# Splitting the one-hot construction for the small-table lookups between VectorE and ScalarE, with the dense and bias preparation and the table loads reordered around it

A Trainium2 kernel in raw Bass, reviewed for correctness before it was run.

## The reference

~~~python
import numpy as np
import jax
import jax.numpy as jnp
def _softmax(x, axis=-1):
    return jax.nn.softmax(x, axis=axis)
def _gelu(x):
    return jax.nn.gelu(x, approximate=True)
def _silu(x):
    return jax.nn.silu(x)
def _sigmoid(x):
    return jax.nn.sigmoid(x)
def _layernorm(x, axis=-1, eps=1e-05):
    m = jnp.mean(x, axis=axis, keepdims=True)
    v = jnp.var(x, axis=axis, keepdims=True)
    return (x - m) / jnp.sqrt(v + eps)
def _scatter_add(tgt, idx, src, axis=0):
    return tgt.at[idx].add(src)
def _segment_sum(src, seg, n):
    return jax.ops.segment_sum(src, seg, n)
kernel_name = 'mk_dlrm_tower_d1_rec_r8_993cc0'
def setup_inputs(seed: int=0):
    np.random.seed(seed)
    _w = jnp.asarray
    def _rec_inputs():
        import jax
        import jax.numpy as jnp
        _tk = jax.random.key(seed)
        ids = jnp.stack([jax.random.randint(jax.random.fold_in(_tk, 200 + f), (512,), 0, v, jnp.int32) for f, v in enumerate([1000, 1250, 125000, 1250, 1250, 1000, 12500, 1250, 12500, 12500, 12500, 1000, 1250, 1250, 1250, 12500, 1000, 1000, 1250, 1000, 1000, 1000, 1250, 12500, 12500, 1000])], axis=1)
        tbl_0 = 0.05 * jax.random.normal(jax.random.fold_in(_tk, 500 + 0), (1000, 128), jnp.float32)
        tbl_1 = 0.05 * jax.random.normal(jax.random.fold_in(_tk, 500 + 1), (1250, 128), jnp.float32)
        tbl_2 = 0.05 * jax.random.normal(jax.random.fold_in(_tk, 500 + 2), (125000, 128), jnp.float32)
        tbl_3 = 0.05 * jax.random.normal(jax.random.fold_in(_tk, 500 + 3), (1250, 128), jnp.float32)
        tbl_4 = 0.05 * jax.random.normal(jax.random.fold_in(_tk, 500 + 4), (1250, 128), jnp.float32)
        tbl_5 = 0.05 * jax.random.normal(jax.random.fold_in(_tk, 500 + 5), (1000, 128), jnp.float32)
        tbl_6 = 0.05 * jax.random.normal(jax.random.fold_in(_tk, 500 + 6), (12500, 128), jnp.float32)
        tbl_7 = 0.05 * jax.random.normal(jax.random.fold_in(_tk, 500 + 7), (1250, 128), jnp.float32)
        tbl_8 = 0.05 * jax.random.normal(jax.random.fold_in(_tk, 500 + 8), (12500, 128), jnp.float32)
        tbl_9 = 0.05 * jax.random.normal(jax.random.fold_in(_tk, 500 + 9), (12500, 128), jnp.float32)
        tbl_10 = 0.05 * jax.random.normal(jax.random.fold_in(_tk, 500 + 10), (12500, 128), jnp.float32)
        tbl_11 = 0.05 * jax.random.normal(jax.random.fold_in(_tk, 500 + 11), (1000, 128), jnp.float32)
        tbl_12 = 0.05 * jax.random.normal(jax.random.fold_in(_tk, 500 + 12), (1250, 128), jnp.float32)
        tbl_13 = 0.05 * jax.random.normal(jax.random.fold_in(_tk, 500 + 13), (1250, 128), jnp.float32)
        tbl_14 = 0.05 * jax.random.normal(jax.random.fold_in(_tk, 500 + 14), (1250, 128), jnp.float32)
        tbl_15 = 0.05 * jax.random.normal(jax.random.fold_in(_tk, 500 + 15), (12500, 128), jnp.float32)
        tbl_16 = 0.05 * jax.random.normal(jax.random.fold_in(_tk, 500 + 16), (1000, 128), jnp.float32)
        tbl_17 = 0.05 * jax.random.normal(jax.random.fold_in(_tk, 500 + 17), (1000, 128), jnp.float32)
        tbl_18 = 0.05 * jax.random.normal(jax.random.fold_in(_tk, 500 + 18), (1250, 128), jnp.float32)
        tbl_19 = 0.05 * jax.random.normal(jax.random.fold_in(_tk, 500 + 19), (1000, 128), jnp.float32)
        tbl_20 = 0.05 * jax.random.normal(jax.random.fold_in(_tk, 500 + 20), (1000, 128), jnp.float32)
        tbl_21 = 0.05 * jax.random.normal(jax.random.fold_in(_tk, 500 + 21), (1000, 128), jnp.float32)
        tbl_22 = 0.05 * jax.random.normal(jax.random.fold_in(_tk, 500 + 22), (1250, 128), jnp.float32)
        tbl_23 = 0.05 * jax.random.normal(jax.random.fold_in(_tk, 500 + 23), (12500, 128), jnp.float32)
        tbl_24 = 0.05 * jax.random.normal(jax.random.fold_in(_tk, 500 + 24), (12500, 128), jnp.float32)
        tbl_25 = 0.05 * jax.random.normal(jax.random.fold_in(_tk, 500 + 25), (1000, 128), jnp.float32)
        _rk = jax.random.fold_in(_tk, 7)
        r_dense_features = -0.000520686 + 1.00062 * jax.random.normal(jax.random.fold_in(_rk, 101), (512, 128), jnp.float32)
        W_top1 = 0.0405887 * jax.random.normal(jax.random.fold_in(_tk, 801), (607, 512), jnp.float32)
        W_top2 = 0.0441942 * jax.random.normal(jax.random.fold_in(_tk, 802), (512, 256), jnp.float32)
        W_top3 = 0.0625 * jax.random.normal(jax.random.fold_in(_tk, 803), (256, 1), jnp.float32)
        b_top1 = jnp.zeros((512,), jnp.float32)
        b_top2 = jnp.zeros((256,), jnp.float32)
        return (r_dense_features, ids, tbl_0, tbl_1, tbl_2, tbl_3, tbl_4, tbl_5, tbl_6, tbl_7, tbl_8, tbl_9, tbl_10, tbl_11, tbl_12, tbl_13, tbl_14, tbl_15, tbl_16, tbl_17, tbl_18, tbl_19, tbl_20, tbl_21, tbl_22, tbl_23, tbl_24, tbl_25, W_top1, b_top1, W_top2, b_top2, W_top3)
    r_dense_features, ids, tbl_0, tbl_1, tbl_2, tbl_3, tbl_4, tbl_5, tbl_6, tbl_7, tbl_8, tbl_9, tbl_10, tbl_11, tbl_12, tbl_13, tbl_14, tbl_15, tbl_16, tbl_17, tbl_18, tbl_19, tbl_20, tbl_21, tbl_22, tbl_23, tbl_24, tbl_25, W_top1, b_top1, W_top2, b_top2, W_top3 = _rec_inputs()
    def _L0_rec_setup():
        import jax, jax.numpy as jnp
        import numpy as np
        F = 26
        N = F + 1
        _TRIU_I, _TRIU_J = np.triu_indices(N, k=1)
        key = jax.random.key(seed)
        k1, k2 = jax.random.split(key)
        B, D = (2048, 128)
        dense_features = jax.random.normal(k1, (B, D), dtype=jnp.float32)
        sparse_features = jax.random.normal(k2, (B, F, D), dtype=jnp.float32)
        return {'dense_features': dense_features, 'sparse_features': sparse_features}
    _L0_rec_all = _L0_rec_setup()
    _L0_rec_in = {k: v for k, v in _L0_rec_all.items() if k in ()}
    del _L0_rec_all
    return {'r_dense_features': r_dense_features, 'ids': ids, 'tbl_0': tbl_0, 'tbl_1': tbl_1, 'tbl_2': tbl_2, 'tbl_3': tbl_3, 'tbl_4': tbl_4, 'tbl_5': tbl_5, 'tbl_6': tbl_6, 'tbl_7': tbl_7, 'tbl_8': tbl_8, 'tbl_9': tbl_9, 'tbl_10': tbl_10, 'tbl_11': tbl_11, 'tbl_12': tbl_12, 'tbl_13': tbl_13, 'tbl_14': tbl_14, 'tbl_15': tbl_15, 'tbl_16': tbl_16, 'tbl_17': tbl_17, 'tbl_18': tbl_18, 'tbl_19': tbl_19, 'tbl_20': tbl_20, 'tbl_21': tbl_21, 'tbl_22': tbl_22, 'tbl_23': tbl_23, 'tbl_24': tbl_24, 'tbl_25': tbl_25, 'W_top1': W_top1, 'b_top1': b_top1, 'W_top2': W_top2, 'b_top2': b_top2, 'W_top3': W_top3}
def reference(r_dense_features, ids, tbl_0, tbl_1, tbl_2, tbl_3, tbl_4, tbl_5, tbl_6, tbl_7, tbl_8, tbl_9, tbl_10, tbl_11, tbl_12, tbl_13, tbl_14, tbl_15, tbl_16, tbl_17, tbl_18, tbl_19, tbl_20, tbl_21, tbl_22, tbl_23, tbl_24, tbl_25, W_top1, b_top1, W_top2, b_top2, W_top3):
    import jax
    import jax.numpy as jnp
    def _L0_rec_ref(dense_features, sparse_features):
        import jax, jax.numpy as jnp
        import numpy as np
        F = 26
        N = F + 1
        _TRIU_I, _TRIU_J = np.triu_indices(N, k=1)
        combined = jnp.concatenate([dense_features[:, None, :], sparse_features], axis=1)
        interactions = jnp.einsum('bnd,bmd->bnm', combined, combined)
        interactions_flat = interactions[:, _TRIU_I, _TRIU_J]
        return jnp.concatenate([dense_features, interactions_flat], axis=1)
    e = jnp.stack([tbl_0[ids[:, 0]], tbl_1[ids[:, 1]], tbl_2[ids[:, 2]], tbl_3[ids[:, 3]], tbl_4[ids[:, 4]], tbl_5[ids[:, 5]], tbl_6[ids[:, 6]], tbl_7[ids[:, 7]], tbl_8[ids[:, 8]], tbl_9[ids[:, 9]], tbl_10[ids[:, 10]], tbl_11[ids[:, 11]], tbl_12[ids[:, 12]], tbl_13[ids[:, 13]], tbl_14[ids[:, 14]], tbl_15[ids[:, 15]], tbl_16[ids[:, 16]], tbl_17[ids[:, 17]], tbl_18[ids[:, 18]], tbl_19[ids[:, 19]], tbl_20[ids[:, 20]], tbl_21[ids[:, 21]], tbl_22[ids[:, 22]], tbl_23[ids[:, 23]], tbl_24[ids[:, 24]], tbl_25[ids[:, 25]]], axis=1)
    z = _L0_rec_ref(r_dense_features, e)
    z = z.reshape(z.shape[0], -1)
    h = jnp.concatenate([z, r_dense_features], axis=1)
    h = jnp.maximum(h @ W_top1 + b_top1, 0.0)
    h = jnp.maximum(h @ W_top2 + b_top2, 0.0)
    y = h @ W_top3
    return y
_drawn_inputs = setup_inputs
def setup_inputs(seed=0):
    import zlib
    import numpy as np
    out = dict(_drawn_inputs(seed))
    spreads = {'b_top1': (0.0, 0.1), 'b_top2': (0.0, 0.1)}
    factors = {}
    for name, (base, spread) in spreads.items():
        noise = np.random.default_rng([zlib.crc32(name.encode()), seed]).standard_normal(out[name].shape)
        drawn = base * np.exp(spread * noise) if base else spread * noise
        out[name] = jnp.asarray(drawn.astype(out[name].dtype))
    for name, factor in factors.items():
        out[name] = (out[name] * factor).astype(out[name].dtype)
    return out
~~~

## The kernel before

This version passed the check below.

~~~python
from contextlib import ExitStack
import concourse.bass as bass
from concourse import mybir
F32 = mybir.dt.float32
F32R = mybir.dt.float32r
I32 = mybir.dt.int32
ALU = mybir.AluOpType
ACT = mybir.ActivationFunctionType
P = 128
LOOKUP = [0, 16, 17, 19, 20, 21, 25]
BANK = 512
SLOTS = 32
PACK = P // SLOTS
NCH = 3
WARM = 14
def chunk_blocks(n_features):
    blocks, at = [], 0
    for c in range(0, n_features - 1, NCH):
        blocks.append((c, c + 1, at, n_features - 1 - c))
        at += n_features - 1 - c
    return blocks, at
def gather_groups(n_tables):
    groups = []
    for f in range(n_tables):
        if f in LOOKUP:
            continue
        if groups and groups[-1][-1] == f - 1 and len(groups[-1]) < BANK // P:
            groups[-1].append(f)
        else:
            groups.append([f])
    return sorted(groups, key=lambda g: -len(g))
def steps(tiles, groups, lookups, gram_banks, spread_banks):
    order = []
    for o in range(lookups):
        order.append(("lookup", 0, o))
        if 1 <= o <= groups:
            order.append(("group", 0, o - 1))
    order += [("group", 0, g) for g in range(lookups - 1, groups)]
    for t in range(tiles):
        last = t == tiles - 1
        if t and not last:
            order += [("layer2", t - 1, m) for m in range(2)]
        order += [("gram", t, q) for q in range(gram_banks // 2)]
        if t and not last:
            order.append(("layer3", t - 1, 0))
        order += [("gram", t, q) for q in range(gram_banks // 2, gram_banks)]
        if not last:
            order.append(("dense", t, 0))
        order += [("spread", t, b) for b in range(spread_banks)]
        if not last:
            order += [("group", t + 1, 0), ("group", t + 1, 1)]
        order += [("pairs", t, h) for h in range(2)]
        if not last:
            order.append(("group", t + 1, 2))
        order += [("layer1", t, h) for h in range(2)]
        if t + 1 < tiles - 1:
            order += [("group", t + 1, g) for g in range(3, groups)]
        elif not last:
            order += [("group", t + 1, g) for g in range(3, groups - 2)]
            order += [("layer2", t, m) for m in range(2)] + [("group", t + 1, groups - 2)]
            order += [("layer3", t, 0), ("dense", t + 1, 0), ("group", t + 1, groups - 1)]
    order += [("layer2", tiles - 1, m) for m in range(2)] + [("layer3", tiles - 1, 0)]
    return order
def build(nc, dense, ids, lookup_ids, tables, W1, W1_pairs, b1, W2, b2, W3, out):
    B, D = dense.shape
    NF = len(tables)
    N = NF + 1
    TILES = B // P
    PACKS = P // PACK
    PAIRS = N * (N - 1) // 2
    BLOCKS, CH = chunk_blocks(N)
    H1, H2 = W1.shape[1], W2.shape[1]
    K1, K2 = H1 // P, H2 // P
    GROUPS = gather_groups(NF)
    NG = len(GROUPS)
    GATHERED = [f for g in GROUPS for f in g]
    COL = {f: i for i, f in enumerate(GATHERED)}
    NL = len(LOOKUP)
    ROWS = tables[LOOKUP[0]].shape[0]
    RCH = -(-ROWS // P)
    RP = ROWS // RCH
    WORK = 4
    RING = 3
    CBANK = BANK // P
    GB = PACKS // CBANK
    BANKS_OF_BLOCKS = [[0, 7], [1, 6], [2, 5, 8], [3, 4]]
    STEPS = steps(TILES, NG, NL, GB, len(BANKS_OF_BLOCKS))
    COPIED_BY = {"gram": ["VA"] * GB, "spread": ["V", "A"] * 2, "pairs": ["V", "A"], "layer2": ["V", "A"],
                 "layer3": ["A"]}
    work = [(what, t, i) for what, t, i in STEPS if what in COPIED_BY]
    NC = K1 + K2 + K2
    assert N % NCH == 0 and CH <= P and K1 == 4 and RP * RCH == ROWS and PACKS == SLOTS and K2 == 2
    with ExitStack() as ctx:
        def sb(name, shape, dt):
            return ctx.enter_context(nc.sbuf_tensor(name, shape, dt))
        def banks(name, n):
            return [ctx.enter_context(nc.psum_tensor(f"{name}{i}", [P, BANK], F32)) for i in range(n)]
        def sem(name):
            return ctx.enter_context(nc.semaphore(name))
        ident = sb("ident", [P, P], F32)
        idx = sb("idx", [P, TILES, NF], I32)
        emb = sb("emb", [P, 2, len(GATHERED), D], F32)
        dense_sb = sb("dense_sb", [P, TILES, D], F32)
        xt = sb("xt", [P, B, SLOTS], F32)
        dense_t = sb("dense_t", [P, B], F32)
        rowid_i = sb("rowid_i", [P, RCH], I32)
        rowid = sb("rowid", [P, RCH], F32)
        want = sb("want", [RP, RING, B], I32)
        table = sb("table", [RP, RING, RCH * D], F32)
        part = [sb(f"part{k}", [RP, RING, RCH * D], F32R) for k in range(2)]
        hot = sb("hot", [RP, RING, RCH, B], F32R)
        gram = sb("gram", [P, N, PACKS], F32)
        z = sb("z", [NCH * PACKS, PACK, CH], F32)
        zt = sb("zt", [CH, NCH, P], F32)
        w1a = sb("w1a", [P, H1], F32)
        w1z = sb("w1z", [CH, NCH, H1], F32)
        w1d = sb("w1d", [P, H1], F32)
        w2 = sb("w2", [P, K1, H2], F32)
        small = sb("small", [NC, P], F32)
        cols = sb("cols", [P, NC], F32)
        h1 = sb("h1", [P, K1, P], F32)
        h2 = sb("h2", [P, K2, P], F32)
        y = sb("y", [1, B], F32)
        tr_ps = banks("tr_ps", 2)
        work_ps = banks("work_ps", WORK)
        mm_ps = banks("mm_ps", 2)
        b1_col, b2_col, w3_col = cols[:, 0:K1], cols[:, K1:K1 + K2], cols[:, K1 + K2:NC]
        s_idx = sem("s_idx")
        s_dense = sem("s_dense")
        s_small = sem("s_small")
        s_w1 = sem("s_w1")
        s_w1z = sem("s_w1z")
        s_w2 = sem("s_w2")
        s_out = sem("s_out")
        s_want = [sem(f"s_want{o}") for o in range(NL)]
        s_table = [sem(f"s_table{o}") for o in range(NL)]
        s_emb = [[sem(f"s_emb{t}_{g}") for g in range(NG)] for t in range(TILES)]
        s_zero = sem("s_zero")
        s_ident = sem("s_ident")
        s_iota = sem("s_iota")
        s_pad = sem("s_pad")
        s_rowid = sem("s_rowid")
        s_part0 = sem("s_part0")
        s_part1 = sem("s_part1")
        s_hot = sem("s_hot")
        s_w1sum = sem("s_w1sum")
        s_zero_col = sem("s_zero_col")
        s_look = sem("s_look")
        s_lcopy = sem("s_lcopy")
        s_tr = sem("s_tr")
        s_tra = sem("s_tra")
        s_work = sem("s_work")
        s_wv = sem("s_wv")
        s_wa = sem("s_wa")
        s_l1 = sem("s_l1")
        s_h1v = sem("s_h1v")
        s_h1a = sem("s_h1a")
        FIRST = 2
        def tr_use(t, g):
            return FIRST + t * NG + g
        def use(what, t, i):
            return work.index((what, t, i))
        def work_bank(what, t, i):
            return work_ps[use(what, t, i) % WORK]
        def copies(engine, u):
            return sum(engine in COPIED_BY[what][i] for what, _, i in work[:u + 1])
        def layer1_ps(m):
            return mm_ps[m // (K1 // 2)][:, m % (K1 // 2) * P:(m % (K1 // 2) + 1) * P]
        def gram_to_sb(copy, t, q, j):
            quad = slice(j * SLOTS, (j + 1) * SLOTS)
            src = work_bank("gram", t, q)[quad, :].rearrange("p (i n) -> p i n", i=CBANK)
            return copy(gram[quad, 0:N - 1, q * CBANK:(q + 1) * CBANK].rearrange("p c i -> p i c"),
                        src[:, :, j * (N - 1):(j + 1) * (N - 1)])
        def columns_to_z(copy, t, b):
            for i, block in enumerate(BANKS_OF_BLOCKS[b]):
                _, r, at, n = BLOCKS[block]
                src = work_bank("spread", t, b)[0:NCH * PACKS, i * P:(i + 1) * P].rearrange("p (j r) -> p j r", j=PACK)
                last = copy(z[:, :, at:at + n], src[:, :, r:r + n])
            return last
        def pairs_to_zt(copy, t, h):
            n = PACK // 2
            src = work_bank("pairs", t, h)[0:CH, 0:n * NCH * PACKS]
            return copy(zt[:].rearrange("p k (q j) -> p j k q", j=PACK)[:, h * n:(h + 1) * n],
                        src.rearrange("p (j k q) -> p j k q", j=n, k=NCH))
        block = ctx.enter_context(nc.Block())
        @block.sync
        def _(sp):
            sp.dma_start(idx[:], ids.rearrange("(t p) f -> p t f", p=P)).then_inc(s_idx, 16)
            full = RP // 16 * 16
            def load_table(o):
                if o >= RING:
                    sp.wait_ge(s_part1, o - RING + 1)
                sp.dma_start(want[:, o % RING, :], lookup_ids[o].partition_broadcast(RP)).then_inc(s_want[o], 16)
                rows = tables[LOOKUP[o]].rearrange("(p c) d -> p (c d)", c=RCH)
                sp.dma_start(table[0:full, o % RING, :], rows[0:full]).then_inc(s_table[o], 16)
                sp.dma_start(table[full:RP, o % RING, :], rows[full:RP]).then_inc(s_table[o], 16)
            load_table(0)
            sp.dma_start(dense_sb[:], dense.rearrange("(t p) d -> p t d", p=P)).then_inc(s_dense, 16)
            sp.dma_start(small[0:K1, :], b1.rearrange("(k p) -> k p", p=P)).then_inc(s_small, 16)
            sp.dma_start(small[K1:K1 + K2, :], b2.rearrange("(k p) -> k p", p=P)).then_inc(s_small, 16)
            sp.dma_start(small[K1 + K2:NC, :], W3.rearrange("(k p) o -> k (p o)", p=P)).then_inc(s_small, 16)
            for o in range(1, RING):
                load_table(o)
            sp.dma_start(w1a[:], W1[0:D, :]).then_inc(s_w1, 16)
            sp.dma_start(w1d[:], W1[D + PAIRS:2 * D + PAIRS, :]).then_inc(s_w1, 16)
            sp.dma_start(w1z[:], W1_pairs.rearrange("k p n -> p k n")).then_inc(s_w1z, 16)
            sp.dma_start(w2[:], W2.rearrange("(k p) n -> p k n", p=P)).then_inc(s_w2, 16)
            for o in range(RING, NL):
                load_table(o)
            sp.wait_ge(s_wa, copies("A", len(work) - 1))
            sp.dma_start(out.rearrange("b o -> o b"), y[:]).then_inc(s_out, 16)
            sp.wait_ge(s_out, 16)
        @block.gpsimd
        def _(pool):
            nc.gpsimd.memset(ident[:], 0.0).then_inc(s_zero, 1)
            nc.gpsimd.iota(rowid_i[:], pattern=[[1, RCH]], base=0, channel_multiplier=RCH).then_inc(s_iota, 1)
            pool.wait_ge(s_zero, 1)
            nc.gpsimd.affine_select(out=ident[:], in_=ident[:], compare_op=ALU.not_equal, fill=1.0, base=0,
                                    pattern=[[-1, P]], channel_multiplier=1).then_inc(s_ident, 1)
            pool.wait_ge(s_idx, 16)
            for t in range(TILES):
                for g, group in enumerate(GROUPS):
                    if t >= 2:
                        pool.wait_ge(s_tr, tr_use(t - 2, g) + 1)
                    for f in group:
                        nc.gpsimd.indirect_dma_start(
                            out=emb[:, t % 2, COL[f], :], out_offset=None, in_=tables[f],
                            in_offset=bass.IndirectOffsetOnAxis(ap=idx[:, t, f:f + 1], axis=0),
                        ).then_inc(s_emb[t][g], 16)
        @block.tensor
        def _(pe):
            def warm():
                pe.wait_ge(s_ident, 1)
                for _ in range(WARM):
                    nc.tensor.matmul(work_ps[0][:, 0:P], ident[:], ident[:], start=True, stop=True)
            def inputs():
                pe.wait_ge(s_dense, 16)
                for t in range(TILES):
                    last = nc.tensor.transpose(tr_ps[0][:, t * P:(t + 1) * P], dense_sb[:, t, :], ident[:])
                last.then_inc(s_tr, 1)
                pe.wait_ge(s_small, 48)
                nc.tensor.transpose(tr_ps[1][:, 0:NC], small[:], ident[0:NC, 0:NC]).then_inc(s_tr, 1)
            def lookup(o):
                if o >= 2:
                    pe.wait_ge(s_lcopy, o - 1)
                for k, made in enumerate((s_part0, s_part1)):
                    pe.wait_ge(made, o + 1)
                    for c in range(RCH):
                        if k == 0:
                            pe.wait_ge(s_hot, o * RCH + c + 1)
                        last = nc.tensor.matmul(mm_ps[o % 2][:, 0:B], part[k][:, o % RING, c * D:(c + 1) * D],
                                                hot[:, o % RING, c, :], start=(c == 0 and k == 0),
                                                stop=(c == RCH - 1 and k == 1))
                last.then_inc(s_look, 1)
            def group(t, g):
                u = tr_use(t, g)
                pe.wait_ge(s_emb[t][g], 16 * len(GROUPS[g]))
                pe.wait_ge(s_tra, u - 1)
                for i, f in enumerate(GROUPS[g]):
                    last = nc.tensor.transpose(tr_ps[u % 2][:, i * P:(i + 1) * P], emb[:, t % 2, COL[f], :],
                                               ident[:])
                last.then_inc(s_tr, 1)
            def bank_free(u):
                if u >= WORK:
                    pe.wait_ge(s_wv, copies("V", u - WORK))
                    pe.wait_ge(s_wa, copies("A", u - WORK))
            def gram_bank(t, q):
                if q == 0:
                    pe.wait_ge(s_tra, tr_use(t, NG - 1) + 1)
                    pe.wait_ge(s_lcopy, NL)
                    pe.wait_ge(s_pad, 1)
                bank_free(use("gram", t, q))
                for i in range(CBANK):
                    s = t * P + (q * CBANK + i) * PACK
                    dst = work_bank("gram", t, q)[:, i * P:i * P + PACK * (N - 1)]
                    last = nc.tensor.matmul(
                        dst.rearrange("p (s n) -> p s n", s=PACK),
                        xt[:, s:s + PACK, :].rearrange("p s n -> p (s n)"), xt[:, s:s + PACK, 0:N - 1],
                        start=True, stop=True)
                last.then_inc(s_work, 1)
            def spread(t, b):
                u = use("gram", t, GB - 1)
                pe.wait_ge(s_wv, copies("V", u))
                pe.wait_ge(s_wa, copies("A", u))
                pe.wait_ge(s_zero_col, 1)
                bank_free(use("spread", t, b))
                for i, block in enumerate(BANKS_OF_BLOCKS[b]):
                    c = BLOCKS[block][0]
                    last = nc.tensor.transpose(work_bank("spread", t, b)[0:NCH * PACKS, i * P:(i + 1) * P],
                                               gram[:, c:c + NCH, :].rearrange("p c q -> p (c q)"), ident[:])
                last.then_inc(s_work, 1)
            def pairs(t, h):
                u = use("spread", t, len(BANKS_OF_BLOCKS) - 1)
                pe.wait_ge(s_wv, copies("V", u))
                pe.wait_ge(s_wa, copies("A", u))
                bank_free(use("pairs", t, h))
                for i in range(PACK // 2):
                    at = i * NCH * PACKS
                    last = nc.tensor.transpose(work_bank("pairs", t, h)[0:CH, at:at + NCH * PACKS],
                                               z[:, h * PACK // 2 + i, :], ident[0:NCH * PACKS, 0:NCH * PACKS])
                last.then_inc(s_work, 1)
            def layer1_dense(t):
                if t == 0:
                    pe.wait_ge(s_w1sum, 1)
                    pe.wait_ge(s_lcopy, NL)
                else:
                    pe.wait_ge(s_h1v, 2 * t)
                    pe.wait_ge(s_h1a, 2 * t)
                for m in range(K1):
                    nc.tensor.matmul(layer1_ps(m), w1a[:, m * P:(m + 1) * P], dense_t[:, t * P:(t + 1) * P],
                                     start=(m % (K1 // 2) == 0), stop=False, skip_group_check=True)
            def layer1_pairs(t, h):
                if t == 0:
                    pe.wait_ge(s_w1z, 16)
                u = use("pairs", t, 1)
                pe.wait_ge(s_wv, copies("V", u))
                pe.wait_ge(s_wa, copies("A", u))
                for m in range(h * K1 // 2, (h + 1) * K1 // 2):
                    for k in range(NCH):
                        last = nc.tensor.matmul(layer1_ps(m), w1z[:, k, m * P:(m + 1) * P], zt[:, k, :],
                                                start=False, stop=(k == NCH - 1), skip_group_check=True)
                last.then_inc(s_l1, 1)
            def layer2(t):
                if t == 0:
                    pe.wait_ge(s_w2, 16)
                for m in range(K2):
                    bank_free(use("layer2", t, m))
                for k in range(K1):
                    pe.wait_ge(s_h1v if k < K1 // 2 else s_h1a, 2 * t + k % (K1 // 2) + 1)
                    for m in range(K2):
                        last = nc.tensor.matmul(work_bank("layer2", t, m)[:, 0:P], w2[:, k, m * P:(m + 1) * P],
                                                h1[:, k, :], start=(k == 0), stop=(k == K1 - 1))
                        if k == K1 - 1:
                            last.then_inc(s_work, 1)
            def layer3(t):
                u = use("layer2", t, K2 - 1)
                pe.wait_ge(s_wv, copies("V", u))
                pe.wait_ge(s_wa, copies("A", u))
                bank_free(use("layer3", t, 0))
                for k in range(K2):
                    last = nc.tensor.matmul(work_bank("layer3", t, 0)[0:1, 0:P], w3_col[:, k:k + 1], h2[:, k, :],
                                            start=(k == 0), stop=(k == K2 - 1))
                last.then_inc(s_work, 1)
            warm()
            inputs()
            for what, t, i in STEPS:
                if what == "lookup":
                    lookup(i)
                elif what == "group":
                    group(t, i)
                elif what == "gram":
                    gram_bank(t, i)
                elif what == "dense":
                    layer1_dense(t)
                elif what == "spread":
                    spread(t, i)
                elif what == "pairs":
                    pairs(t, i)
                elif what == "layer1":
                    layer1_pairs(t, i)
                elif what == "layer2" and i == 0:
                    layer2(t)
                elif what == "layer3":
                    layer3(t)
        @block.vector
        def _(dve):
            def rows():
                dve.wait_ge(s_iota, 1)
                nc.vector.tensor_copy(rowid[:], rowid_i[:]).then_inc(s_rowid, 1)
                dve.wait_ge(s_rowid, 1)
            def one_hot(o):
                dve.wait_ge(s_want[o], 16)
                for c in range(RCH):
                    nc.vector.tensor_scalar(hot[:, o % RING, c, :], want[:, o % RING, :], rowid[0:RP, c:c + 1], None,
                                            ALU.is_equal).then_inc(s_hot, 1)
            def build(o):
                if o >= RING:
                    dve.wait_ge(s_look, o - RING + 1)
                one_hot(o)
                dve.wait_ge(s_part0, o + 1)
                nc.vector.tensor_tensor(part[1][:, o % RING, :], table[:, o % RING, :],
                                        part[0][:, o % RING, :].bitcast(F32), ALU.subtract).then_inc(s_part1, 1)
            def gram_copy(t, q):
                dve.wait_ge(s_work, use("gram", t, q) + 1)
                for j in range(PACK // 2):
                    last = gram_to_sb(nc.vector.tensor_copy, t, q, j)
                last.then_inc(s_wv, 1)
            def spread_copy(t, b):
                dve.wait_ge(s_work, use("spread", t, b) + 1)
                columns_to_z(nc.vector.tensor_copy, t, b).then_inc(s_wv, 1)
            def pairs_copy(t):
                dve.wait_ge(s_work, use("pairs", t, 0) + 1)
                pairs_to_zt(nc.vector.tensor_copy, t, 0).then_inc(s_wv, 1)
            def w1_sum():
                dve.wait_ge(s_w1, 32)
                nc.vector.tensor_tensor(w1a[:], w1a[:], w1d[:], ALU.add).then_inc(s_w1sum, 1)
            def relu(out_, in_, bias):
                return nc.vector.tensor_scalar(out_, in_, bias, 0.0, ALU.add, ALU.max)
            def layer1_relu(t):
                if t == 0:
                    dve.wait_ge(s_tra, FIRST)
                dve.wait_ge(s_l1, 2 * t + 1)
                for m in range(K1 // 2):
                    relu(h1[:, m, :], layer1_ps(m), b1_col[:, m:m + 1]).then_inc(s_h1v, 1)
            def layer2_relu(t):
                dve.wait_ge(s_work, use("layer2", t, 0) + 1)
                relu(h2[:, 0, :], work_bank("layer2", t, 0)[:, 0:P], b2_col[:, 0:1]).then_inc(s_wv, 1)
            rows()
            nc.vector.memset(xt[:, :, N:SLOTS], 0.0).then_inc(s_pad, 1)
            build(0)
            build(1)
            nc.vector.memset(gram[:, N - 1, :], 0.0).then_inc(s_zero_col, 1)
            for what, t, i in STEPS:
                if what == "lookup" and i + 2 < NL:
                    build(i + 2)
                elif what == "lookup" and i == NL - 1:
                    w1_sum()
                elif what == "gram":
                    gram_copy(t, i)
                elif what == "spread" and i % 2 == 0:
                    spread_copy(t, i)
                elif what == "pairs" and i == 0:
                    pairs_copy(t)
                elif what == "layer1" and i == 0:
                    layer1_relu(t)
                elif what == "layer2" and i == 0:
                    layer2_relu(t)
        @block.scalar
        def _(act):
            def build(o):
                act.wait_ge(s_table[o], 32)
                if o >= RING:
                    act.wait_ge(s_look, o - RING + 1)
                nc.scalar.copy(part[0][:, o % RING, :], table[:, o % RING, :]).then_inc(s_part0, 1)
            def lookup_copy(o):
                act.wait_ge(s_look, o + 1)
                nc.scalar.copy(xt[:, :, LOOKUP[o] + 1], mm_ps[o % 2][:, 0:B]).then_inc(s_lcopy, 1)
            def group_copy(t, g):
                u = tr_use(t, g)
                n, f = len(GROUPS[g]), GROUPS[g][0] + 1
                act.wait_ge(s_tr, u + 1)
                nc.scalar.copy(xt[:, t * P:(t + 1) * P, f:f + n].rearrange("p s f -> p f s"),
                               tr_ps[u % 2][:, 0:n * P].rearrange("p (f s) -> p f s", f=n)).then_inc(s_tra, 1)
            def gram_copy(t, q):
                act.wait_ge(s_work, use("gram", t, q) + 1)
                for j in range(PACK // 2, PACK):
                    last = gram_to_sb(nc.scalar.copy, t, q, j)
                last.then_inc(s_wa, 1)
            def spread_copy(t, b):
                act.wait_ge(s_work, use("spread", t, b) + 1)
                columns_to_z(nc.scalar.copy, t, b).then_inc(s_wa, 1)
            def pairs_copy(t):
                act.wait_ge(s_work, use("pairs", t, 1) + 1)
                pairs_to_zt(nc.scalar.copy, t, 1).then_inc(s_wa, 1)
            def relu(out_, in_, bias):
                return nc.scalar.activation(out_, in_, ACT.Relu, bias=bias)
            def layer1_relu(t):
                act.wait_ge(s_l1, 2 * t + 2)
                for m in range(K1 // 2, K1):
                    relu(h1[:, m, :], layer1_ps(m), b1_col[:, m:m + 1]).then_inc(s_h1a, 1)
            def layer2_relu(t):
                act.wait_ge(s_work, use("layer2", t, 1) + 1)
                relu(h2[:, 1, :], work_bank("layer2", t, 1)[:, 0:P], b2_col[:, 1:2]).then_inc(s_wa, 1)
            def result(t):
                act.wait_ge(s_work, use("layer3", t, 0) + 1)
                nc.scalar.copy(y[0:1, t * P:(t + 1) * P], work_bank("layer3", t, 0)[0:1, 0:P]).then_inc(s_wa, 1)
            build(0)
            act.wait_ge(s_tr, 1)
            nc.scalar.copy(xt[:, :, 0], tr_ps[0][:, 0:B])
            nc.scalar.copy(dense_t[:], tr_ps[0][:, 0:B]).then_inc(s_tra, 1)
            build(1)
            act.wait_ge(s_tr, 2)
            nc.scalar.copy(cols[:], tr_ps[1][:, 0:NC]).then_inc(s_tra, 1)
            act.wait_ge(s_tra, 2)
            for what, t, i in STEPS:
                if what == "lookup":
                    if i + 2 < NL:
                        build(i + 2)
                    lookup_copy(i)
                elif what == "group":
                    group_copy(t, i)
                elif what == "gram":
                    gram_copy(t, i)
                elif what == "spread" and i % 2 == 1:
                    spread_copy(t, i)
                elif what == "pairs" and i == 1:
                    pairs_copy(t)
                elif what == "layer1" and i == 1:
                    layer1_relu(t)
                elif what == "layer2" and i == 1:
                    layer2_relu(t)
                elif what == "layer3":
                    result(t)
N_TABLES = 26
def kernel(**inputs):
    import numpy as np
    import concourse.bacc as bacc
    from concourse.bass_utils import run_bass_kernel_spmd
    nc = bacc.Bacc("TRN2", target_bir_lowering=False, num_devices=1)
    names = ["r_dense_features", "ids"] + [f"tbl_{f}" for f in range(N_TABLES)]
    names += ["W_top1", "b_top1", "W_top2", "b_top2", "W_top3"]
    arrays = {name: np.ascontiguousarray(inputs[name]) for name in names}
    arrays["lookup_ids"] = np.ascontiguousarray(arrays["ids"][:, LOOKUP].T)
    W1, D, N = arrays["W_top1"], arrays["r_dense_features"].shape[1], N_TABLES + 1
    blocks, rows = chunk_blocks(N)
    W1_pairs = np.zeros((NCH, rows, W1.shape[1]), W1.dtype)
    for q in range(NCH):
        for c0, r0, at, n in blocks:
            c = c0 + q
            first = D + c * N - c * (c + 1) // 2
            W1_pairs[q, at + c + 1 - r0:at + n] = W1[first:first + N - 1 - c]
    arrays["W1_pairs"] = W1_pairs
    aps = {name: nc.dram_tensor(f"in_{name}", a.shape, mybir.dt.from_np(a.dtype), kind="ExternalInput").ap()
           for name, a in arrays.items()}
    out = nc.dram_tensor("out", (arrays["ids"].shape[0], 1), F32, kind="ExternalOutput").ap()
    build(nc, aps["r_dense_features"], aps["ids"], aps["lookup_ids"],
          [aps[f"tbl_{f}"] for f in range(N_TABLES)],
          aps["W_top1"], aps["W1_pairs"], aps["b_top1"], aps["W_top2"], aps["b_top2"], aps["W_top3"], out)
    r = run_bass_kernel_spmd(nc, [{f"in_{name}": a for name, a in arrays.items()}], core_ids=[0])
    return r.results[0]["out"]
~~~

## The change

Seven of the 1000-row tables are looked up by matmul against a one-hot matrix built in eight chunks of 125 rows. VectorE built all eight; now it builds seven, and ScalarE builds the last as `Relu(1 - |want - row|)`. Row numbers are stored negated so that one tensor serves as the ScalarE bias and as the VectorE addend. The dense and bias transposes move behind the first lookup, and the fourth table load moves ahead of the weight loads, so that lookups start earlier.

~~~diff
--- before.py
+++ after.py
@@ -7,8 +7,9 @@
 ALU = mybir.AluOpType
 ACT = mybir.ActivationFunctionType
 P = 128
 LOOKUP = [0, 16, 17, 19, 20, 21, 25]
+ACT_CHUNKS = 1
 BANK = 512
 SLOTS = 32
 PACK = P // SLOTS
 NCH = 3
@@ -32,8 +33,10 @@
 def steps(tiles, groups, lookups, gram_banks, spread_banks):
     order = []
     for o in range(lookups):
         order.append(("lookup", 0, o))
+        if o == 0:
+            order.append(("inputs", 0, 0))
         if 1 <= o <= groups:
             order.append(("group", 0, o - 1))
     order += [("group", 0, g) for g in range(lookups - 1, groups)]
     for t in range(tiles):
@@ -77,8 +80,9 @@
     COL = {f: i for i, f in enumerate(GATHERED)}
     NL = len(LOOKUP)
     ROWS = tables[LOOKUP[0]].shape[0]
     RCH = -(-ROWS // P)
+    VCH = RCH - ACT_CHUNKS
     RP = ROWS // RCH
     WORK = 4
     RING = 3
     CBANK = BANK // P
@@ -102,10 +106,11 @@
         emb = sb("emb", [P, 2, len(GATHERED), D], F32)
         dense_sb = sb("dense_sb", [P, TILES, D], F32)
         xt = sb("xt", [P, B, SLOTS], F32)
         dense_t = sb("dense_t", [P, B], F32)
-        rowid_i = sb("rowid_i", [P, RCH], I32)
-        rowid = sb("rowid", [P, RCH], F32)
+        minus_row_i = sb("minus_row_i", [P, RCH], I32)
+        minus_row = sb("minus_row", [P, RCH], F32)
+        apart = sb("apart", [RP, B], F32)
         want = sb("want", [RP, RING, B], I32)
         table = sb("table", [RP, RING, RCH * D], F32)
         part = [sb(f"part{k}", [RP, RING, RCH * D], F32R) for k in range(2)]
         hot = sb("hot", [RP, RING, RCH, B], F32R)
@@ -142,8 +147,10 @@
         s_rowid = sem("s_rowid")
         s_part0 = sem("s_part0")
         s_part1 = sem("s_part1")
         s_hot = sem("s_hot")
+        s_hot_act = sem("s_hot_act")
+        s_apart = sem("s_apart")
         s_w1sum = sem("s_w1sum")
         s_zero_col = sem("s_zero_col")
         s_look = sem("s_look")
         s_lcopy = sem("s_lcopy")
@@ -189,8 +196,9 @@
             full = RP // 16 * 16
             def load_table(o):
                 if o >= RING:
                     sp.wait_ge(s_part1, o - RING + 1)
+                    sp.wait_ge(s_hot_act, (o - RING + 1) * ACT_CHUNKS)
                 sp.dma_start(want[:, o % RING, :], lookup_ids[o].partition_broadcast(RP)).then_inc(s_want[o], 16)
                 rows = tables[LOOKUP[o]].rearrange("(p c) d -> p (c d)", c=RCH)
                 sp.dma_start(table[0:full, o % RING, :], rows[0:full]).then_inc(s_table[o], 16)
                 sp.dma_start(table[full:RP, o % RING, :], rows[full:RP]).then_inc(s_table[o], 16)
@@ -198,23 +206,23 @@
             sp.dma_start(dense_sb[:], dense.rearrange("(t p) d -> p t d", p=P)).then_inc(s_dense, 16)
             sp.dma_start(small[0:K1, :], b1.rearrange("(k p) -> k p", p=P)).then_inc(s_small, 16)
             sp.dma_start(small[K1:K1 + K2, :], b2.rearrange("(k p) -> k p", p=P)).then_inc(s_small, 16)
             sp.dma_start(small[K1 + K2:NC, :], W3.rearrange("(k p) o -> k (p o)", p=P)).then_inc(s_small, 16)
-            for o in range(1, RING):
+            for o in range(1, RING + 1):
                 load_table(o)
             sp.dma_start(w1a[:], W1[0:D, :]).then_inc(s_w1, 16)
             sp.dma_start(w1d[:], W1[D + PAIRS:2 * D + PAIRS, :]).then_inc(s_w1, 16)
             sp.dma_start(w1z[:], W1_pairs.rearrange("k p n -> p k n")).then_inc(s_w1z, 16)
             sp.dma_start(w2[:], W2.rearrange("(k p) n -> p k n", p=P)).then_inc(s_w2, 16)
-            for o in range(RING, NL):
+            for o in range(RING + 1, NL):
                 load_table(o)
             sp.wait_ge(s_wa, copies("A", len(work) - 1))
             sp.dma_start(out.rearrange("b o -> o b"), y[:]).then_inc(s_out, 16)
             sp.wait_ge(s_out, 16)
         @block.gpsimd
         def _(pool):
             nc.gpsimd.memset(ident[:], 0.0).then_inc(s_zero, 1)
-            nc.gpsimd.iota(rowid_i[:], pattern=[[1, RCH]], base=0, channel_multiplier=RCH).then_inc(s_iota, 1)
+            nc.gpsimd.iota(minus_row_i[:], pattern=[[-1, RCH]], base=0, channel_multiplier=-RCH).then_inc(s_iota, 1)
             pool.wait_ge(s_zero, 1)
             nc.gpsimd.affine_select(out=ident[:], in_=ident[:], compare_op=ALU.not_equal, fill=1.0, base=0,
                                     pattern=[[-1, P]], channel_multiplier=1).then_inc(s_ident, 1)
             pool.wait_ge(s_idx, 16)
@@ -245,10 +253,12 @@
                     pe.wait_ge(s_lcopy, o - 1)
                 for k, made in enumerate((s_part0, s_part1)):
                     pe.wait_ge(made, o + 1)
                     for c in range(RCH):
-                        if k == 0:
-                            pe.wait_ge(s_hot, o * RCH + c + 1)
+                        if k == 0 and c < VCH:
+                            pe.wait_ge(s_hot, o * VCH + c + 1)
+                        elif k == 0:
+                            pe.wait_ge(s_hot_act, o * ACT_CHUNKS + c - VCH + 1)
                         last = nc.tensor.matmul(mm_ps[o % 2][:, 0:B], part[k][:, o % RING, c * D:(c + 1) * D],
                                                 hot[:, o % RING, c, :], start=(c == 0 and k == 0),
                                                 stop=(c == RCH - 1 and k == 1))
                 last.then_inc(s_look, 1)
@@ -341,12 +351,13 @@
                     last = nc.tensor.matmul(work_bank("layer3", t, 0)[0:1, 0:P], w3_col[:, k:k + 1], h2[:, k, :],
                                             start=(k == 0), stop=(k == K2 - 1))
                 last.then_inc(s_work, 1)
             warm()
-            inputs()
             for what, t, i in STEPS:
                 if what == "lookup":
                     lookup(i)
+                elif what == "inputs":
+                    inputs()
                 elif what == "group":
                     group(t, i)
                 elif what == "gram":
                     gram_bank(t, i)
@@ -365,14 +376,15 @@
         @block.vector
         def _(dve):
             def rows():
                 dve.wait_ge(s_iota, 1)
-                nc.vector.tensor_copy(rowid[:], rowid_i[:]).then_inc(s_rowid, 1)
+                nc.vector.tensor_copy(minus_row[:], minus_row_i[:]).then_inc(s_rowid, 1)
                 dve.wait_ge(s_rowid, 1)
             def one_hot(o):
                 dve.wait_ge(s_want[o], 16)
-                for c in range(RCH):
-                    nc.vector.tensor_scalar(hot[:, o % RING, c, :], want[:, o % RING, :], rowid[0:RP, c:c + 1], None,
+                for c in range(VCH):
+                    nc.vector.tensor_scalar(hot[:, o % RING, c, :], want[:, o % RING, :],
+                                            minus_row[0:RP, c:c + 1], 0.0, ALU.add,
                                             ALU.is_equal).then_inc(s_hot, 1)
             def build(o):
                 if o >= RING:
                     dve.wait_ge(s_look, o - RING + 1)
@@ -431,11 +443,27 @@
                 act.wait_ge(s_table[o], 32)
                 if o >= RING:
                     act.wait_ge(s_look, o - RING + 1)
                 nc.scalar.copy(part[0][:, o % RING, :], table[:, o % RING, :]).then_inc(s_part0, 1)
+                act.wait_ge(s_want[o], 16)
+                if o == 0:
+                    act.wait_ge(s_rowid, 1)
+                for c in range(VCH, RCH):
+                    nc.scalar.activation(apart[:], want[:, o % RING, :], ACT.Abs,
+                                         bias=minus_row[0:RP, c:c + 1]).then_inc(s_apart, 1)
+                    act.wait_ge(s_apart, o * ACT_CHUNKS + c - VCH + 1)
+                    nc.scalar.activation(hot[:, o % RING, c, :], apart[:], ACT.Relu, bias=1.0,
+                                         scale=-1.0).then_inc(s_hot_act, 1)
             def lookup_copy(o):
                 act.wait_ge(s_look, o + 1)
                 nc.scalar.copy(xt[:, :, LOOKUP[o] + 1], mm_ps[o % 2][:, 0:B]).then_inc(s_lcopy, 1)
+            def inputs_copy():
+                act.wait_ge(s_tr, 1)
+                nc.scalar.copy(xt[:, :, 0], tr_ps[0][:, 0:B])
+                nc.scalar.copy(dense_t[:], tr_ps[0][:, 0:B]).then_inc(s_tra, 1)
+                act.wait_ge(s_tr, 2)
+                nc.scalar.copy(cols[:], tr_ps[1][:, 0:NC]).then_inc(s_tra, 1)
+                act.wait_ge(s_tra, 2)
             def group_copy(t, g):
                 u = tr_use(t, g)
                 n, f = len(GROUPS[g]), GROUPS[g][0] + 1
                 act.wait_ge(s_tr, u + 1)
@@ -464,20 +492,16 @@
             def result(t):
                 act.wait_ge(s_work, use("layer3", t, 0) + 1)
                 nc.scalar.copy(y[0:1, t * P:(t + 1) * P], work_bank("layer3", t, 0)[0:1, 0:P]).then_inc(s_wa, 1)
             build(0)
-            act.wait_ge(s_tr, 1)
-            nc.scalar.copy(xt[:, :, 0], tr_ps[0][:, 0:B])
-            nc.scalar.copy(dense_t[:], tr_ps[0][:, 0:B]).then_inc(s_tra, 1)
             build(1)
-            act.wait_ge(s_tr, 2)
-            nc.scalar.copy(cols[:], tr_ps[1][:, 0:NC]).then_inc(s_tra, 1)
-            act.wait_ge(s_tra, 2)
             for what, t, i in STEPS:
                 if what == "lookup":
                     if i + 2 < NL:
                         build(i + 2)
                     lookup_copy(i)
+                elif what == "inputs":
+                    inputs_copy()
                 elif what == "group":
                     group_copy(t, i)
                 elif what == "gram":
                     gram_copy(t, i)
~~~

## The check

The check is the build for the chip, then a run in the instruction-level simulator with its race detector on. The run must end, and the outputs must be finite and agree with the reference within bounds. The ways it can end:

A. it passes
B. a data race: two accesses to the same memory (SBUF, PSUM or DRAM) that nothing orders, a PSUM bank conflict among them
C. a semaphore race: a wait that different increments can meet, or an increment or clear that is not ordered with a wait and can change what the wait sees
D. deadlock or hang: instructions wait on each other for ever, whether the build finds the cycle, the simulator stops, or the run times out
E. NaN or inf turns up in an output or on the way
F. wrong values: finite, but they differ from the reference by more than the check allows
G. a read of memory that was never written or still holds another tile's data, or an access out of bounds
H. the build refuses the kernel: no space, an operand or instruction that the hardware rules do not allow, or a check of the builder such as low-precision accumulation
I. the chip stops the program with an error

## The review, before the run

Constants: `ROWS` = 1000, so `RCH` = 8, `RP` = 125, `VCH` = 7 and `ACT_CHUNKS` = 1. `NL` = 7, `RING` = 3, and the gather groups have sizes 4, 4, 4, 3, 3, 1, so `NG` = 6.

**`apart` (least trusted).** This is a single unringed buffer, written by Abs and read by Relu, both on ScalarE.
- The read after write is covered by `act.wait_ge(s_apart, o * ACT_CHUNKS + c - VCH + 1)`. That is o+1 against one increment per build.
- The next build's Abs overwrites `apart` with no semaphore wait on the previous Relu. Both run on one strict FIFO engine, with the `part[0]` copy between them, so the earlier read precedes the later write. A checker that demands a semaphore for this too would report a race.
- Successive Abs writes are ordered by the `s_apart` wait between them.

**`want`.** It has a second reader now. Slot reuse waits for VectorE through `s_part1 >= o - RING + 1` and for ScalarE through `sp.wait_ge(s_hot_act, (o - RING + 1) * ACT_CHUNKS)`. For o = 3 that is 1, the Relu of build 0, which follows that build's Abs read. Safe.

**`hot`.** Chunks 0 to 6 come from VectorE and chunk 7 from ScalarE. PE waits for `o * VCH + c + 1` on `s_hot`, with 7 increments per table, and for o+1 on `s_hot_act`. The k = 1 pass reuses chunks already waited for. Both writers wait for `s_look >= o - RING + 1` before reusing a slot.

**`minus_row`.** VectorE writes it once. ScalarE waits for `s_rowid >= 1` in build 0, which covers its later builds in program order.

**Deadlock.**
- `load_table(3)` now precedes the weight loads. It needs `s_part1` = 1 and `s_hot_act` = 1, which depend only on table 0, the iota and the row cast. Dense and small loads are issued earlier, so PE `inputs()` is not blocked.
- Loads 4, 5 and 6 need builds 1, 2 and 3. Build 3 needs lookup 0. None waits for the weights.
- ScalarE runs build 0, 1, 2, copy 0, inputs, build 3, copy 1, group 0. PE runs lookup 0, inputs, lookup 1, group 0. Build 6 needs `s_look` = 4; lookup 3 needs `s_lcopy` = 2, which is already issued. No cycle.
- `w1_sum` comes after build 6, and its loads are issued before `load_table(4)`.

**Moved inputs.** The "inputs" step still precedes group 0, so `FIRST = 2` and the `s_tr`/`s_tra` numbering hold. Group 0 reuses `tr_ps[0]` after `s_tra` >= 1 and group 1 reuses `tr_ps[1]` after 2. "inputs" is absent from `COPIED_BY`, so bank numbering is unchanged. VectorE ignores the step. The consumers of `cols`, `dense_t` and `xt[:, :, 0]` still sit behind later `s_tra` waits.

**Numerics.** The iota gives -(8p + c), matching the `(p c) d` row layout. All values are integers of magnitude near 1000 or less and exact in fp32. `(want + minus_row) == 0.0` gives 0 or 1. `Relu(1 - |d|)` gives 1 at d = 0 and 0 for any other integer. Both are exact in float32r. The argument order matches the existing `relu` helper.

**Operands.** Abs reads int32 `want` on ScalarE, which is new here; that engine computes in fp32 internally. The immediate bias of 1.0 and the negative iota steps are also new. The Trainium skill's ScalarE page allows immediate scale and bias and lists abs and relu as filler in every table set. ScalarE already wrote float32r through the `part[0]` copy.

**Space.** The tensors sum to 209,248 bytes per partition before and 211,296 with `apart`. The Trainium skill's SBUF page gives about 208 KiB usable, or 212,992 bytes. About 1.7 KB remains for small constants, which is tight but fits. PSUM stays at 8 banks and semaphores number about 69.

Uninitialised reads: `apart`, `hot` and the 125 used partitions of `minus_row` are all written before use.

Chances: A 83%, B 6%, C 1%, D 2%, E 1%, F 2%, G 1%, H 4%, I 0%.

Forecast: A

## The result

The version failed with a data race.

~~~text
RaceCondition: Single-core race (core 0)
WRITE(apart) without proper synchronization with prior op READ(apart) which is Activation instruction #3, but this WRITE is only synchronized with Activation instructions through #2.
Prior Instruction I-1460 : ACT Activation wait:S[s_apart]>=1 out=[dt.float32r@hot_set+3584:[[12288, 125], [1, 512]]] in=[dt.float32@apart_set:[[512, 125], [1, 512]], 1, -1, 0] func=ActivationFunctionType.Relu  update:S[s_hot_act]++1
Current Instruction I-1464 : ACT Activation wait:S[s_want1]>=16 out=[dt.float32@apart_set:[[512, 125], [1, 512]]] in=[dt.int32@want_set+512:[[1536, 125], [1, 512]], dt.float32@minus_row_set+7:[[8, 125], [1, 1]], 1, 0] func=ActivationFunctionType.Abs  update:S[s_apart]++1
~~~

## The repair

A later version passed the same check. Against the failing version:

~~~diff
--- before.py
+++ after.py
@@ -448,9 +448,12 @@
                 if o == 0:
                     act.wait_ge(s_rowid, 1)
                 for c in range(VCH, RCH):
+                    done = o * ACT_CHUNKS + c - VCH
+                    if done:
+                        act.wait_ge(s_hot_act, done)
                     nc.scalar.activation(apart[:], want[:, o % RING, :], ACT.Abs,
                                          bias=minus_row[0:RP, c:c + 1]).then_inc(s_apart, 1)
-                    act.wait_ge(s_apart, o * ACT_CHUNKS + c - VCH + 1)
+                    act.wait_ge(s_apart, done + 1)
                     nc.scalar.activation(hot[:, o % RING, c, :], apart[:], ACT.Relu, bias=1.0,
                                          scale=-1.0).then_inc(s_hot_act, 1)
             def lookup_copy(o):
~~~

## Why

`apart` is one buffer of `[RP, B]` with no ring. Every ScalarE `build(o)` writes it with the Abs and then reads it with the Relu, which writes chunk 7 of `hot`. The write-to-read side is guarded: `act.wait_ge(s_apart, o * ACT_CHUNKS + c - VCH + 1)` holds the Relu until its own Abs has completed. The other side, the previous Relu's read before the next Abs's write, has no wait at all. The Relu's completion goes to `s_hot_act`, and in the failing version only PE and the sync engine wait on that semaphore. ScalarE never does.

The operands in the message identify the two trips. The prior instruction writes `hot_set+3584`, and 3584 is 7 × 512, so it is chunk 7 in ring slot 0. With its wait `s_apart` >= 1 it is the Relu of `build(0)`. The current instruction reads `want_set+512`, which is slot 1, and waits on `s_want1`. It is the Abs of `build(1)`.

The numbers #3 and #2 fit the order of `build(0)`: the `part[0]` copy is first, the Abs second, the Relu third.
- Before its Relu, ScalarE waited for `s_apart` >= 1, so completion is established through the Abs, #2.
- After the Relu, `build(1)` waits for `s_table[1]` and `s_want[1]`. Both come from DMAs issued with no wait on ScalarE work, since 1 < `RING`.
- The `s_look` wait is skipped for the same reason, and the `s_rowid` wait applies only to o = 0.

So nothing proves that #3 has finished reading when the Abs starts to write. The checker does not take ScalarE's program order as proof that an earlier instruction has completed.

The tool stops at the first pair, but by count every later trip except that of `build(3)` is open too.
- Before the Abs of `build(2)`, ScalarE's waits reach no ScalarE instruction later than the Abs of `build(1)`.
- Before `build(3)`, `inputs_copy` ends with `act.wait_ge(s_tra, 2)`. It waits for the `cols` copy, which comes after the Relu of `build(2)`, so by the message's count "through" an instruction this trip is covered.
- For o >= 4 the wait `s_look` >= o - 2 means that PE has seen `s_hot_act` >= o - 2. That covers the Relus through `build(o - 3)`.
- `lookup_copy(o - 3)`, which precedes `build(o)`, gives the same bound, and `load_table(o)`'s wait on `s_hot_act` is also o - 2.
- The Relu that matters is that of `build(o - 1)`, two further on.

The repair adds `done = o * ACT_CHUNKS + c - VCH` and `act.wait_ge(s_hot_act, done)`. With `ACT_CHUNKS` = 1 and c = 7, `done` equals o, and o Relus precede the Abs of `build(o)`. Each increments `s_hot_act` once, so the wait is met exactly when the last earlier Relu has completed. It cannot block for ever, because it waits only on earlier instructions of the same engine. This is an actual ordering edge, so it cures the race in the terms in which the checker states it.

`if done:` leaves out a wait for zero in the first trip. `act.wait_ge(s_apart, done + 1)` is the old value rewritten and changes nothing.

The repaired version passed with only this change. The `inputs` move, the earlier fourth table load, the new `hot` and `want` waits and the Abs/Relu arithmetic were therefore not at fault under this check. Giving `apart` several slots is not run.

## On a chip

Harm on a chip looks unlikely, since ScalarE takes its instructions in order and the `part[0]` copy of 1024 elements per partition lies between the Relu and the next Abs; this is inferred from the code. The Trainium skill's VectorE page on perf modes reports stale data for same-engine reads after writes without a semaphore, a ScalarE accumulator output among them, but gives nothing on a write after a read. Nothing shown settles the matter for this pair.

## The review in hindsight

The review named the exact pair and chose another letter. It wrote that the Abs overwrites `apart` "with no semaphore wait on the previous Relu", then closed the point with "Both run on one strict FIFO engine, with the `part[0]` copy between them, so the earlier read precedes the later write." It even added that "A checker that demands a semaphore for this too would report a race", and still gave B only 6%.

What it assumed unchecked is that issue order on one engine counts as completion. The code argued otherwise. The line just below the Abs, `act.wait_ge(s_apart, ...)`, is a ScalarE wait on ScalarE's own instruction, and `dve.wait_ge(s_rowid, 1)` and `act.wait_ge(s_tra, 2)` do the same elsewhere.

Nor did the earlier passing version vouch for the bare reuse. In it no engine read an SBUF scratch buffer and later overwrote it by itself over several trips; `apart` is the first. "Successive Abs writes are ordered by the `s_apart` wait between them" is true, but says nothing about the Relu's read.

The check was stated to run with its race detector on, so for this pair the question was what that detector accepts. Listing ScalarE's own waits before `build(1)`'s Abs would have shown none that covers the Relu.

## What to carry to other kernels

When an engine gets a scratch buffer that it writes, reads and writes again, count both sides: the read needs a wait or an explicit drain that covers the write, and the next write needs a wait or an explicit drain that covers the last read, even on the same engine. If a semaphore already counts the reader's completion, check whether a wait on it for the number of earlier reads gives the missing edge, as it did here, and check that those reads come earlier in that engine's own program. Under this race detector, a buffer reuse justified only by ScalarE's FIFO order is still an open suspicion.
